# A change to a kernel

A Trainium2 kernel in raw Bass. Each change is traced through the code before it is run; then its result is given, and at the end why.

## The inputs

From the reference program:

~~~python
kernel_name = 'mk_adaln_attn_ffn_d1_seqx_r8_1f92c8'
~~~

The reference program's inputs, by name, type and shape:

~~~text
x: float32 [4, 256, 256]
cond_2048: float32 [4, 256]
L0_cond_W_ih: float32 [256, 768]
L0_cond_W_hh: float32 [256, 768]
L0_cond_b_ih: float32 [768]
L0_cond_b_hh: float32 [768]
L0_attn_w_gate: float32 [1408, 256]
L0_attn_norm_gate: float32 [256]
L0_attn_w_down: float32 [256, 704]
L0_attn_norm_down: float32 [704]
L0_ffn_gate_w: float32 [16, 256]
L0_ffn_w13: float32 [16, 352, 256]
L0_ffn_w2: float32 [16, 256, 176]
L0_ffn_sw13: float32 [704, 256]
L0_ffn_sw2: float32 [256, 352]
~~~

## The kernel

This version passes the check below. Parts that the changes do not touch are left out, as marked.

~~~python
from contextlib import ExitStack
import concourse.bass as bass
from concourse import mybir
F32 = mybir.dt.float32
F32R = mybir.dt.float32r
F16 = mybir.dt.float16
BF16 = mybir.dt.bfloat16
ALU = mybir.AluOpType
ACT = mybir.ActivationFunctionType
X = mybir.AxisListType.X
P = 128
D = 256
NC = D // P
NB = 4
T = 256
STEPS = P // NB
TILES = T // STEPS
FF = 704
FC = 6
UNITS = ((0, 256), (256, 256), (512, 192))
E, TOPK, EI = 16, 6, 176
ROWS = E * EI
SI = 2 * EI
NF = (ROWS + SI + P - 1) // P
NSH = NF - ROWS // P
ORDER = [*range(ROWS // P, NF), *range(ROWS // P)]
BLOCK = 2 * P
BLOCKS = TILES // 2
RING = 16
KK = 4
HALO = NB * (KK - 1)
WS = 256.0
MAGIC = 12582912.0
EPS_NORM, EPS_Q, QMAX = 1e-8, 1e-5, 127.0
S_HT, S_STAT, S_AMAX, S_MAG, S_Q, S_QT = 1, 2, 3, 5, 6, 7
S_UNIT = (8, 11, 14)
S_K2, S_MAG2, S_Q2, S_Q2T, S_DOWN, S_X1T = 18, 21, 22, 23, 24, 25
S_CONV, S_HALO = (26, 27, 28, 29), 30
R_LOG, R_DIFF, R_SIG, R_EXP, R_SUM, R_P, R_TOP, R_SIX, R_REP, R_SEL, R_C3, R_CT = 0, 0, 1, 2, 3, 4, 5, 6, 7, 8, 9, 11
R_EARLY = 28
M_G, M_U, M_SIG, M_T2, M_C, M_A, M_SPLIT = 0, 1, 2, 3, 3, 4, 5
M_OUT = ((7, 8, 8), (6, 6, 7), (6, 7, 8), (7, 8, 9))
WARM = {0: 3, 1: 4, 58: 4, 59: 4, 60: 3, 61: 5, 62: 5, 63: 5}
FIRST_WARM = {29: 6, 30: 12, 31: 12}
M_RESULT, M_KEEP = 6, 7
def start(j):
    return 2 + (9 * j) // 4
def at_slot(q, after, B, lo=0):
    slot = [start(j) + (after if isinstance(after, int) else after[j % 4]) for j in range(NF)]
    last = [(j, B - 1) for j in range(lo, NF) if slot[j] == q + 2 * STEPS and not (isinstance(B, int) and B == 0)]
    return last + [(j, B) for j in range(lo, NF) if slot[j] == q and not (isinstance(B, int) and B >= BLOCKS)]
def last_tile(n):
    return isinstance(n, int) and n == TILES - 1
def kept(n, B):
    return n // 2 if isinstance(n, int) else B + 1
PREP = NF + (NF + 1) // 2
PREP_EARLY = 10
PREP_AT = [*range(9, 29, 2), *[q for q in range(STEPS + 7, 3 * STEPS) if 5 <= q % STEPS < 17 or 22 <= q % STEPS < 26]][:PREP]
GROUP = 2 * P
GROUPS = T * NB // GROUP
GI_AT = 3
Q_ABS, Q_SUM, Q_RED, Q_CLIP, Q_INV, Q_DIV, Q_TERN = 0, 6, 7, 8, 9, 10, 11
# ... lines 63 to 65 left out
def adaln_kernel(nc, xT, xtok, w_ih, w_hh, condT, b_ih, b_hh, wgT, wdT, ng, nd, gwT, w13, w2, sel, idf, idb, out):
    ctx = ExitStack()
    with ctx:
        def sb(name, shape, dt):
            return ctx.enter_context(nc.sbuf_tensor(name, shape, dt))
        def pb(name, shape, dt):
            return ctx.enter_context(nc.psum_tensor(name, shape, dt))
        def sem(name):
            return ctx.enter_context(nc.semaphore(name))
        whh_hi, whh_lo = sb("whh_hi", [P, NC, 768], F16), sb("whh_lo", [P, NC, 768], F16)
        tg, td = sb("tg", [P, NC, 2 * FF], BF16), sb("td", [P, FC, D], BF16)
        identf, identb = sb("identf", [P, P], F32), sb("identb", [P, P], BF16)
# ... lines 78 to 117 left out
        def at(name, shape, dt, size):
            t = nc.alloc_sbuf_tensor_at(name, shape, dt, offset=place[0])
            place[0] += size
            return t
# ... lines 122 to 143 left out
        bR, bZ = pb("bR", [P, 512], F32), pb("bZ", [P, 512], F32)
# ... lines 145 to 149 left out
        R = bR[:, 0:RING * 8].rearrange("p (s c b) -> p s c b", s=RING, c=NC)
        Z = bZ[:, 0:RING * 8].rearrange("p (s c b) -> p s c b", s=RING, c=NC)
        N = bN[:, 0:RING * 24].rearrange("p (s c b e) -> p s c b e", s=RING, c=NC, e=3)
# ... lines 153 to 155 left out
        gi_dram = nc.dram_tensor("gi_scratch", [TILES + 1, P, STEPS * 24], F32, kind="Internal").ap()
        names = """ld_whh ld_x ld_const ld_quant x_split w_split x_hi w_hi gi_pe gi_ev gi_out gi_in0 gi_in1 gi_used
            setup zero banks_set x_low ld_w0 ld_w1 ld_x0 b_scaled whh_high h0_high whh_split
            r_ready n_ready z_ready r_done z_done n_summed n_done h_hi h_full h_lo hist_done
            q_abs q_pe q_step q_tern
            st_in0 st_in1 st_in2 prep_hi prep_lo
# ... lines 162 to 167 left out
        S = {n: sem(n) for n in names}
        block = ctx.enter_context(nc.Block())
        def some(count):
            return not isinstance(count, int) or count > 0
        def in_register(e, count):
            return count if isinstance(count, int) else e.snap(e.to_reg(count))
        def fixed(e, count):
            if isinstance(count, int):
                return count
            count = in_register(e, count)
            e.wait_ge(S["setup"], 1)
            return count
        def opened(B):
            return not (isinstance(B, int) and B >= BLOCKS)
        def flat(ap):
            return ap.rearrange("p a b -> p (a b)")
        def program(e, gru, rest):
            def half(i, par, prep=None, with_gru=True, attn=True, moe=True):
                m = 2 * i + par
                for s in range(STEPS):
                    if with_gru:
                        gru(m, par, s)
                    B, q = (i - 1, s) if par else (i - 2, STEPS + s)
                    rest(s, prep, m - 1 if attn else None, 1 - par, B if moe else None, q)
            half(0, 0, prep=0, attn=False, moe=False)
            half(0, 1, prep=1, moe=False)
            half(1, 0, prep=2, moe=False)
            half(1, 1)
            with e.Fori(2, TILES // 2) as i:
                half(i, 0)
                half(i, 1)
            half(TILES // 2, 0, with_gru=False)
            half(TILES // 2, 1, with_gru=False, attn=False)
            half(TILES // 2 + 1, 0, with_gru=False, attn=False)
            for q in range(M_RESULT + 1):
                rest(q, None, None, 0, BLOCKS, q)
        def prep_piece(prep, s):
            return PREP_AT.index(STEPS * prep + s) if prep is not None and STEPS * prep + s in PREP_AT else None
        def gi_piece(prep, s):
            k = -1 if prep is None else STEPS * prep + s - GI_AT
            return (1 + k // 12, k // 2 % 6, k % 2) if 0 <= k < 12 * (GROUPS - 1) else None
        def prep_views(k):
            if k < NF:
                return (stage[:, k % 3, :].rearrange("p (g c f) -> p g c f", g=2, c=NC), w13_hi[:, k], w13_lo[:, k])
            f = 2 * (k - NF)
            n = min(2, NF - f)
            return (stage[:, k % 3, 0:n * D].rearrange("p (f d) -> p f d", f=n), w2_hi[:, f:f + n, :], w2_lo[:, f:f + n, :])
        def released(j, B):
            return ("m_a", NF * B + j + 1) if j < NSH else ("m_t2", (NF - NSH) * B + j - NSH + 1)
        @block.sync
        def _(e):
            e.dma_start(xf[:, :, 0:GROUP], xT[:, :, 0:GROUP]).then_inc(S["ld_x0"], 16)
            e.dma_start(wf[:, :, 0:384], w_ih[:, :, 0:384]).then_inc(S["ld_w0"], 16)
            e.dma_start(wf[:, :, 384:768], w_ih[:, :, 384:768]).then_inc(S["ld_w1"], 16)
            e.dma_start(whf[:, :, :], w_hh).then_inc(S["ld_whh"], 16)
            e.dma_start(cond[:, :, :], condT).then_inc(S["ld_whh"], 16)
            e.dma_start(bias[:, 0, :], b_ih).then_inc(S["ld_whh"], 16)
            e.dma_start(bias[:, 1, :], b_hh).then_inc(S["ld_whh"], 16)
            e.dma_start(xf[:, :, GROUP:1024], xT[:, :, GROUP:1024]).then_inc(S["ld_x"], 16)
            e.dma_start(wgf[:, :, :], wgT).then_inc(S["ld_quant"], 16)
            e.dma_start(wdf[:, :, :], wdT).then_inc(S["ld_quant"], 16)
            e.dma_start(identf[:, :], idf).then_inc(S["ld_const"], 16)
            e.dma_start(identb[:, :], idb).then_inc(S["ld_const"], 16)
            e.dma_start(selb[:, :], sel).then_inc(S["ld_const"], 16)
            e.dma_start(gw[:, :, :], gwT).then_inc(S["ld_const"], 16)
            e.dma_start(ng_b[:, :], ng.broadcast_to([P, D])).then_inc(S["ld_const"], 16)
            e.dma_start(nd_b[:, :], nd.broadcast_to([P, FF])).then_inc(S["ld_const"], 16)
            def tile(dram, n):
                return dram[n] if isinstance(n, int) else dram[bass.ds(n, 1), :, :].rearrange("a p f -> (a p) f")
            def loads(m, par, gru=True, attn=True):
                if gru:
                    e.wait_ge(S["gi_used"], m)
                    e.dma_start(flat(gi[:, 1 - par, :, :]), tile(gi_dram, m + 1)).then_inc(S[f"gi_in{1 - par}"], 16)
                if attn:
                    if some(m - 2):
                        e.wait_ge(S["x1_dve"], m - 2)
                    e.dma_start(xt[:, 1 - par, :], tile(xtok, m - 1)).then_inc(S[f"xt_in{1 - par}"], 16)
            def result(B):
                e.wait_ge(S["y_done"], B + 1)
                for k in range(2):
                    e.dma_start(tile(out, 2 * B + k), yt[:, k, :]).then_inc(S["y_out"], 16)
            def prep_load(k):
                if k >= 3:
                    e.wait_ge(S["prep_lo"], k - 2)
                src = w13[:, k, :] if k < NF else w2[:, 512 * (k - NF):min(512 * (k - NF + 1), NF * D)]
                e.dma_start(stage[:, k % 3, 0:src.shape[1]], src).then_inc(S[f"st_in{k % 3}"], 16)
            for g, pieces in ((1, range(6)), (2, range(6, PREP_EARLY)), (3, range(PREP_EARLY, PREP_EARLY + 3))):
                for k in pieces:
                    prep_load(k)
                e.wait_ge(S["gi_ev"], 6 * (g + 1))
                for k in range(2):
                    o = 2 * STEPS * (g - 1) + STEPS * k
                    e.dma_start(gi_dram[2 * g + k], flat(gis[:, o:o + STEPS, :])).then_inc(S["gi_out"], 16)
                if g == 1:
                    e.wait_ge(S["gi_out"], 32)
                    loads(1, 1)
            e.dma_start(gi_dram[TILES], flat(gis[:, T - 3 * STEPS:T - 2 * STEPS, :])).then_inc(S["gi_out"], 16)
            for k in range(PREP_EARLY + 3, PREP):
                prep_load(k)
                if k == NF:
                    e.wait_ge(S["gi_out"], 16 * (TILES - 1))
                    loads(2, 0)
            loads(3, 1)
            with e.Fori(2, TILES // 2) as i:
                loads(2 * i, 0)
                loads(2 * i + 1, 1)
                result(i - 2)
            loads(TILES, 0, gru=False)
            result(2)
            result(3)
            e.wait_ge(S["y_out"], 16 * TILES)
        @block.tensor
        def _(e):
            e.wait_ge(S["zero"], 1)
            for bank in (bR, bZ, bN):
                mm = e.matmul(bank[:, :], zer[:, 0:P], zer[:, :], start=True, stop=True)
            mm.then_inc(S["banks_set"], 1)
            def project(g, m6, terms=range(3 * NC)):
                q = 6 * g + m6
                for t in terms:
                    if g == 0 and m6 % 3 == 0 and t == 0:
                        e.wait_ge(S["x_hi"], 1)
                        e.wait_ge(S["w_hi"], 1 + m6 // 3)
                    if g == 0 and m6 == 0 and t == NC:
                        e.wait_ge(S["x_split"], 1)
                    if g == 0 and m6 % 3 == 0 and t == 2 * NC:
                        e.wait_ge(S["w_split"], 1 + m6 // 3)
                    if g > 0 and m6 == 0 and t == 0:
                        e.wait_ge(S["x_low"], g)
                    if t == 0 and q > 3:
                        e.wait_ge(S["gi_ev"], q - 3)
                    (wt, xp), k = ((wh, xh), (wh, xl), (wl, xh))[t // NC], t % NC
                    mm = e.matmul(gi_banks[q % 4][:, 0:GROUP], wt[:, k, m6 * P:(m6 + 1) * P], xp[:, k, GROUP * g:GROUP * (g + 1)],
                                  start=(t == 0), stop=(t == 3 * NC - 1))
                    if t == 3 * NC - 1:
                        mm.then_inc(S["gi_pe"], 1)
            for m6 in range(6):
                project(0, m6)
            e.wait_ge(S["whh_split"], 1)
            def gate(out_of, g, wts, part):
                for c in range(NC):
                    for k in range(NC):
                        for wt in wts:
                            mm = e.matmul(out_of(c), wt[:, k, g * D + c * P:g * D + (c + 1) * P],
                                          h16[:, part, 12 * k + 2:12 * k + 12:3],
                                          start=False, stop=False, skip_group_check=True)
                return mm
            def gru(m, par, s):
                n, slot = 32 * m + s, s % RING
                r_of, z_of = lambda c: R[:, slot, c, :], lambda c: Z[:, slot, c, :]
                e.wait_ge(S["h_hi"], n + 1)
                gate(r_of, 0, (whh_hi, whh_lo), 0)
                gate(lambda c: N[:, slot, c, :, 0], 2, (whh_lo,), 0)
                e.wait_ge(S["h_lo"], n + 1)
                gate(r_of, 0, (whh_hi,), 1).then_inc(S["r_ready"], 1)
                for c in range(NC):
                    for k in range(NC):
                        mm = e.matmul(N[:, slot, c, :, 0:2].rearrange("p b e -> p e b"),
                                      whh_hi[:, k, 2 * D + c * P:2 * D + (c + 1) * P],
                                      h16[:, :, 12 * k + 2:12 * k + 12:3],
                                      start=False, stop=False, skip_group_check=True)
                mm.then_inc(S["n_ready"], 1)
                gate(z_of, 1, (whh_hi, whh_lo), 0)
                gate(z_of, 1, (whh_hi,), 1).then_inc(S["z_ready"], 1)
            def attn(s, n, npar, B):
                if s == S_HT:
                    e.wait_ge(S["hist_done"], 4 * n + 4)
                    if some(n):
                        e.wait_ge(S["x1T_act"], n)
                    for c in range(NC):
                        mm = e.transpose(bA[:, c * P:(c + 1) * P], hist[:, npar, c, :], identf[:, :])
                    mm.then_inc(S["ht_pe"], 1)
                if s == S_QT:
                    e.wait_ge(S["q_dve"], n + 1)
                    for c in range(NC):
                        mm = e.transpose(bA16[:, c * P:(c + 1) * P], qb[:, c * P:(c + 1) * P], identb[:, :])
                    mm.then_inc(S["qT_pe"], 1)
                for u, (off, w) in enumerate(UNITS):
                    if s == S_UNIT[u]:
                        if u == 0:
                            e.wait_ge(S["qT_act"], n + 1)
                            e.wait_ge(S["q_tern"], 6)
                        else:
                            e.wait_ge(S["v_dve"], 3 * n + u)
                        for g in range(2):
                            for k in range(NC):
                                mm = e.matmul(bA[:, 256 * g:256 * g + w], qT[:, k, :], tg[:, k, FF * g + off:FF * g + off + w],
                                              start=(k == 0), stop=(k == NC - 1))
                        mm.then_inc(S["gu_pe"], 1)
                if s == S_Q2T:
                    e.wait_ge(S["q2_dve"], n + 1)
                    for c in range(FC):
                        w = min(P, FF - c * P)
                        mm = e.transpose(bA16[0:w, c * P:(c + 1) * P], q2b[:, c * P:c * P + w], identb[:, :])
                    mm.then_inc(S["q2T_pe"], 1)
                if s == S_DOWN:
                    e.wait_ge(S["q2T_act"], n + 1)
                    for c in range(FC):
                        w = min(P, FF - c * P)
                        mm = e.matmul(bA[:, 0:D], q2T[0:w, c, :], td[0:w, c, :], start=(c == 0), stop=(c == FC - 1))
                    mm.then_inc(S["down_pe"], 1)
                if s == S_X1T:
                    e.wait_ge(S["x1_dve"], n + 1)
                    for c in range(NC):
                        mm = e.transpose(bA[:, c * P:(c + 1) * P], x1[:, npar, c * P:(c + 1) * P], identf[:, :])
                    mm.then_inc(S["x1T_pe"], 1)
            def keep_warm(count):
                for _ in range(count):
                    e.matmul(bM[1][:, 0:256], identb[:, :], tg[:, 0, 0:256], start=True, stop=True)
            def logits(t, B):
                e.wait_ge(S["conv_sum"], 3 * (2 * B + 1 + t))
                if some((NF - NSH) * B):
                    e.wait_ge(S["m_t2"], (NF - NSH) * B)
                for c in range(NC):
                    mm = e.matmul(bM[0][:, t * E:(t + 1) * E], xc[:, c, t * P:(t + 1) * P], gw[:, c, :],
                                  start=(c == 0), stop=(c == NC - 1))
                mm.then_inc(S["r_log"], 1)
            def moe(q, B):
                if q in WARM and not (isinstance(B, int) and B >= BLOCKS - 1):
                    if q == min(w for w in WARM if w >= STEPS):
                        e.wait_ge(S["m_t2"], (NF - NSH) * (B + 1) - 1)
                    keep_warm(WARM[q])
                if q == R_LOG and opened(B):
                    logits(1, B)
                if q == R_CT and opened(B):
                    count = fixed(e, B + 1)
                    e.wait_ge(S["r_c3"], count)
                    if some(NF * B):
                        e.wait_ge(S["m_a"], NF * B)
                    for t in range(2):
                        mm = e.transpose(bC16[0:48, t * P:(t + 1) * P], c3[:, t, :], identb[:, :])
                    mm.then_inc(S["r_cT"], 1)
                for stage_at, gu, done in ((M_G, 0, "m_g"), (M_U, 1, "m_u")):
                    for j, B_ in at_slot(q, stage_at, B):
                        f, bank = ORDER[j], bM[j % 2]
                        if gu == 0 and j == 0:
                            e.wait_ge(S["xhi_act"], B_ + 1)
                            e.wait_ge(S["xlo_pool"], B_ + 1)
                            e.wait_ge(S["prep_lo"], PREP)
                            e.wait_ge(S["r_d"], B_ + 1)
                        if gu == 0 and j >= 2:
                            name, count = released(j - 2, B_)
                            e.wait_ge(S[name], count)
                        terms = [(wt, xp, k) for wt, xp in ((w13_hi, xc_hi), (w13_lo, xc_hi), (w13_hi, xc_lo)) for k in range(NC)]
                        for t, (wt, xp, k) in enumerate(terms):
                            mm = e.matmul(bank[:, 256 * gu:256 * gu + 256], wt[:, f, gu, k, :], xp[:, k, :],
                                          start=(t == 0), stop=(t == len(terms) - 1))
                        mm.then_inc(S[done], 1)
                for j, B_ in at_slot(q, M_C, B, NSH):
                    if (j - NSH) % 2 == 0:
                        if j == NSH:
                            e.wait_ge(S["r_cT_act"], B_ + 1)
                        else:
                            e.wait_ge(S["m_a"], NF * B_ + j)
                        for d in range(2):
                            mm = e.matmul(bC[:, 256 * d:256 * d + 256], selb[:, (j + d - NSH) * P:(j + d - NSH + 1) * P], cT[:, :],
                                          start=True, stop=True)
                        mm.then_inc(S["m_c"], 1)
                for piece, wt in enumerate((w2_hi, w2_lo, w2_hi)):
                    for j, B_ in at_slot(q, [o[piece] for o in M_OUT], B):
                        if piece == 0:
                            if j == 0 and some(B_):
                                e.wait_ge(S["y_done"], B_)
                            e.wait_ge(S["m_hi"], NF * B_ + j + 1)
                        if piece == 2:
                            e.wait_ge(S["m_lo"], NF * B_ + j + 1)
                        part = act_lo if piece == 2 else act_hi
                        for t in range(2):
                            mm = e.matmul(bO[:, t * D:(t + 1) * D], part[:, j % 2, t * P:(t + 1) * P], wt[:, ORDER[j], :],
                                          start=(j == 0 and t == 0 and piece == 0), stop=(j == NF - 1 and piece == 2),
                                          skip_group_check=True)
                        if piece == 2:
                            mm.then_inc(S["m_o"], 1)
            def rest(s, prep, n, npar, B, q):
                if prep == 1 and s == 0:
                    e.wait_ge(S["ld_const"], 96)
                if gi_piece(prep, s):
                    g, m6, second = gi_piece(prep, s)
                    project(g, m6, range(3 * second, 3 * second + 3))
                if prep == 0 and s == Q_SUM:
                    e.wait_ge(S["q_abs"], 6)
                    e.wait_ge(S["setup"], 1)
                    e.matmul(bA[:, 0:6], ones[:, :], qp[:, :], start=True, stop=True).then_inc(S["q_pe"], 1)
                if prep == 2 and s in FIRST_WARM:
                    keep_warm(FIRST_WARM[s])
                if n is not None:
                    attn(s, n, npar, B)
                if B is not None:
                    moe(q, B)
                if n is not None and npar == 1 and s == R_EARLY:
                    logits(0, kept(n, B))
            program(e, gru, rest)
        @block.scalar
        def _(e):
            e.wait_ge(S["zero"], 3)
            e.activation(junk[:, 0:1], h_mul[:, 0, 0:1], ACT.Sigmoid)
            e.wait_ge(S["ld_x0"], 16)
            e.activation(xh[:, :, 0:GROUP], xf[:, :, 0:GROUP], ACT.Copy).then_inc(S["x_hi"], 1)
# ... lines 466 to 470 left out
            def projected(g, m6):
                q = 6 * g + m6
                dst = gi[:, :, :, 4 * m6:4 * m6 + 4].rearrange("p t s b -> p (t s) b") if g == 0 else \
                    gis[:, 2 * STEPS * (g - 1):2 * STEPS * g, 4 * m6:4 * m6 + 4]
                e.wait_ge(S["gi_pe"], q + 1)
                e.activation(dst, gi_banks[q % 4][:, 0:GROUP].rearrange("p (s b) -> p s b", b=NB),
                             ACT.Identity, scale=WS, bias=bsc[:, 0, m6:m6 + 1]).then_inc(S["gi_ev"], 1)
            for m6 in range(6):
                projected(0, m6)
            def gru(m, par, s):
                n, slot = 32 * m + s + 1, s % RING
                e.wait_ge(S["r_ready"], n)
                e.activation(n_mul[:, :, 2], flat(R[:, slot, :, :]), ACT.Sigmoid, scale=1 / WS).then_inc(S["r_done"], 1)
                e.wait_ge(S["z_ready"], n)
                e.activation(h_mul[:, :, 2], flat(Z[:, slot, :, :]), ACT.Sigmoid, scale=1 / WS).then_inc(S["z_done"], 1)
                e.wait_ge(S["n_summed"], n)
                e.activation(steps[:, slot, 1:25].rearrange("p (a b) -> p a b", b=3)[:, :, 0:3:2],
                             n_sum[:, :, 2:3].broadcast_to([P, 8, 2]), ACT.Tanh, scale=1 / WS).then_inc(S["n_done"], 1)
            def attn(s, n, npar):
                if s == S_STAT:
                    e.wait_ge(S["ht_pe"], n + 1)
                    e.activation(junk[:, :], bA[:, 0:D], ACT.Square, accum_out=sm[:, SS:SS + 1]).then_inc(S["sq_act"], 1)
                if s == S_QT:
                    e.wait_ge(S["qT_pe"], n + 1)
                    e.activation(flat(qT[:, :, :]), bA16[:, 0:D], ACT.Copy).then_inc(S["qT_act"], 1)
                for u, (off, w) in enumerate(UNITS):
                    if s == S_UNIT[u] + 1:
                        if some(3 * n + u):
                            e.wait_ge(S["gt_dve"], 3 * n + u)
                        e.wait_ge(S["gu_pe"], 3 * n + u + 1)
                        e.activation(sg[:, 0:w], bA[:, 0:w], ACT.Sigmoid, scale=sm[:, OSC:OSC + 1]).then_inc(S["sg_act"], 1)
                    if s == S_UNIT[u] + 3:
                        e.wait_ge(S["v_dve"], 3 * n + u + 1)
                        e.activation(junk[:, 0:w], v[:, off:off + w], ACT.Square,
                                     accum_out=sm[:, SS2 + u:SS2 + u + 1]).then_inc(S["sq2_act"], 1)
                if s == S_Q2T:
                    e.wait_ge(S["q2T_pe"], n + 1)
                    last = FF - (FC - 1) * P
                    e.activation(flat(q2T[:, 0:FC - 1, :]), bA16[:, 0:(FC - 1) * P], ACT.Copy)
                    e.activation(q2T[0:last, FC - 1, :], bA16[0:last, (FC - 1) * P:FC * P], ACT.Copy).then_inc(S["q2T_act"], 1)
                if s == S_X1T:
                    if some(n):
                        e.wait_ge(S["conv_tap"], 4 * n)
                    e.wait_ge(S["x1T_pe"], n + 1)
                    e.activation(x1T[:, :, HALO + npar * P:HALO + npar * P + P], bA[:, 0:D].rearrange("p (c t) -> p c t", c=NC),
                                 ACT.Copy).then_inc(S["x1T_act"], 1)
                if s == S_HALO and npar == 1 and not last_tile(n):
                    e.wait_ge(S["conv_tap"], 4 * n + 4)
                    e.activation(x1T[:, :, 0:HALO], x1T[:, :, BLOCK:BLOCK + HALO], ACT.Copy).then_inc(S["halo_act"], 1)
            def moe(q, B):
                if q == 0 and opened(B):
                    e.wait_ge(S["conv_sum"], 3 * (2 * B + 2))
                    if some(NF * B):
                        e.wait_ge(S["m_u"], NF * B)
                    e.activation(xc_hi[:, :, :], xc[:, :, :], ACT.Copy).then_inc(S["xhi_act"], 1)
                if q == R_SIG and opened(B):
                    e.wait_ge(S["r_d"], B + 1)
                    e.activation(rt[:, 1, :, 0:E], rt[:, 0, :, 0:E], ACT.Sigmoid)
                    e.activation(rt[:, 2, :, 0:E], rt[:, 0, :, 0:E], ACT.Sigmoid, scale=-1.0).then_inc(S["r_sig"], 1)
                if q == R_CT and opened(B):
                    e.wait_ge(S["r_cT"], B + 1)
                    e.activation(cT[:, :], bC16[0:48, 0:BLOCK], ACT.Copy).then_inc(S["r_cT_act"], 1)
                for j, B_ in at_slot(q, M_SIG, B):
                    if some(NF * B_ + max(0, j - 2)):
                        e.wait_ge(S["m_lo"], NF * B_ + max(0, j - 2))
                    e.wait_ge(S["m_u"], NF * B_ + j + 1)
                    e.activation(act[:, j % 3, :], bM[j % 2][:, 0:256], ACT.Sigmoid).then_inc(S["m_sig"], 1)
                for j, B_ in at_slot(q, M_SPLIT, B):
                    if some(NF * B_ + max(0, j - 1)):
                        e.wait_ge(S["m_o"], NF * B_ + max(0, j - 1))
                    e.wait_ge(S["m_a"], NF * B_ + j + 1)
                    e.activation(act_hi[:, j % 2, :], act[:, j % 3, :], ACT.Copy).then_inc(S["m_hi"], 1)
            def rest(s, prep, n, npar, B, q):
                if prep == 0 and s < 2 * (GROUPS - 1) and s % 2 == 0:
                    if s == 0:
                        e.wait_ge(S["ld_x"], 16)
                    cols = slice(GROUP * (1 + s // 2), GROUP * (2 + s // 2))
                    e.activation(xh[:, :, cols], xf[:, :, cols], ACT.Copy).then_inc(S["x_hi"], 1)
                if gi_piece(prep, s) and gi_piece(prep, s)[2]:
                    projected(*gi_piece(prep, s)[:2])
                k = prep_piece(prep, s)
                if k is not None:
                    if k == 0:
                        e.wait_ge(S["x_low"], GROUPS - 1)
                        e.wait_ge(S["w_split"], 2)
                        e.wait_ge(S["whh_split"], 1)
                    if k == PREP_EARLY:
                        e.wait_ge(S["gi_pe"], 6 * GROUPS)
                    if k == NF:
                        e.wait_ge(S["q_tern"], 6)
                        e.wait_ge(S["gi_out"], 16 * (TILES - 1))
                    e.wait_ge(S[f"st_in{k % 3}"], 16 * (k // 3 + 1))
                    src, hi, _ = prep_views(k)
                    e.activation(hi, src, ACT.Copy).then_inc(S["prep_hi"], 1)
                if n is not None:
                    attn(s, n, npar)
                if B is not None:
                    moe(q, B)
            program(e, gru, rest)
        @block.vector
        def _(e):
            e.memset(zer[:, :], 0.0).then_inc(S["zero"], 1)
            e.memset(n_mul[:, :, :], 0.0)
            e.memset(h_mul[:, :, :], 0.0)
            e.memset(h16[:, :, :], 0.0)
            e.memset(tmpl[:, :, :], 0.0)
            e.memset(x1T[:, :, 0:HALO], 0.0)
            e.memset(rt[:, 4, :, E:E + 2], -1.0)
            e.memset(steps[:, :, :], 0.0).then_inc(S["zero"], 1)
            e.wait_ge(S["zero"], 2)
            e.memset(n_mul[:, :, 1], 1.0)
            e.memset(h_mul[:, :, 1], -1.0).then_inc(S["zero"], 1)
            e.wait_ge(S["x_hi"], 1)
            e.tensor_tensor(xl[:, :, 0:GROUP], xf[:, :, 0:GROUP], xh[:, :, 0:GROUP].bitcast(F32), ALU.subtract).then_inc(S["x_split"], 1)
            for k in range(2):
                cols = slice(384 * k, 384 * k + 384)
                e.wait_ge(S["w_hi"], k + 1)
                e.tensor_tensor(wl[:, :, cols], wf[:, :, cols], wh[:, :, cols].bitcast(F32), ALU.subtract).then_inc(S["w_split"], 1)
            e.wait_ge(S["ld_whh"], 64)
            e.tensor_scalar(whh_hi[:, :, :], whf[:, :, :], WS, None, ALU.mult).then_inc(S["whh_high"], 1)
            e.wait_ge(S["whh_high"], 1)
            e.scalar_tensor_tensor(whh_lo[:, :, :], whf[:, :, :], WS, whh_hi[:, :, :], ALU.mult, ALU.subtract).then_inc(S["whh_split"], 1)
            h_at = lambda ap: ap.rearrange("p (c b) -> p c b", c=NC)
            e.tensor_copy(h_at(steps[:, 0, 2:25:3]), cond[:, :, :])
            e.tensor_copy(h_at(h16[:, 0, 2:24:3]), cond[:, :, :]).then_inc(S["h0_high"], 1)
            e.wait_ge(S["h0_high"], 1)
            e.tensor_tensor(h_at(h16[:, 1, 2:24:3]), cond[:, :, :], h_at(h16[:, 0, 2:24:3]), ALU.subtract)
            e.wait_ge(S["b_scaled"], 2)
            for c in range(NC):
                e.tensor_scalar(tmpl[:, 4 * c:4 * c + 4, 0], n_mul[:, 0:4, 1], bsc[:, 1, 4 + c:5 + c], None, ALU.mult)
            e.tensor_scalar(tmpl[:, :, 1], n_mul[:, :, 0], 0.0, None, ALU.mult).then_inc(S["zero"], 1)
            e.wait_ge(S["zero"], 4)
            e.wait_ge(S["banks_set"], 1)
            e.wait_ge(S["gi_ev"], 6)
            def seed(which, par, s):
                src, o, r = gi[:, par if s < STEPS else 1 - par], s % STEPS, s % RING
                if which == 0:
                    return e.tensor_copy(R[:, r:r + 8].rearrange("p s c b -> p s (c b)"), src[:, o:o + 8, 0:8])
                if which == 1:
                    e.tensor_copy(N[:, r:r + 8, :, :, 2].rearrange("p s c b -> p s (c b)"), src[:, o:o + 8, 16:24])
                    return e.tensor_copy(N[:, r:r + 8, :, :, 0:2].rearrange("p s c b e -> p s (c b) e"),
                                         tmpl[:, :, :].rearrange("p (a f) e -> p a f e", a=1).broadcast_to([P, 8, 8, 2]))
                return e.tensor_copy(Z[:, r:r + 8].rearrange("p s c b -> p s (c b)"), src[:, o:o + 8, 8:16])
            seed(0, 0, 0)
            seed(1, 0, 0).then_inc(S["h_hi"], 1)
            seed(2, 0, 0).then_inc(S["h_lo"], 1)
            def gru(m, par, s):
                n, slot, nxt = 32 * m + s + 1, s % RING, (s + 1) % RING
                if s % 8 == 0:
                    if some(4 * m + s // 8 - 1):
                        e.wait_ge(S["hist_done"], 4 * m + s // 8 - 1)
                e.wait_ge(S["r_done"], n)
                e.wait_ge(S["n_ready"], n)
                e.tensor_tensor_scan(flat(n_sum[:, :, :]), flat(n_mul[:, :, :]), N[:, slot].rearrange("p c b e -> p (c b e)"),
                                     0.0, ALU.mult, ALU.add).then_inc(S["n_summed"], 1)
                if s % 8 == 0:
                    if s == STEPS - 8:
                        if some(8 * m + 8 * par):
                            e.wait_ge(S[f"gi_in{1 - par}"], 8 * m + 8 * par)
                    seed(0, par, s + 8)
                if s % 8 == 1:
                    seed(1, par, s + 7)
                if s % 8 == 2:
                    e.wait_ge(S["z_done"], n)
                    last = seed(2, par, s + 6)
                    if s == STEPS - 14:
                        last.then_inc(S["gi_used"], 1)
                e.wait_ge(S["n_done"], n)
                e.wait_ge(S["z_done"], n)
                row, nrow = steps[:, slot, 1:25], steps[:, nxt, 0:24]
                e.tensor_tensor_scan(h16[:, 0, :], flat(h_mul[:, :, :]), row, 0.0, ALU.mult, ALU.add).then_inc(S["h_hi"], 1)
                e.tensor_tensor_scan(nrow, flat(h_mul[:, :, :]), row, 0.0, ALU.mult, ALU.add).then_inc(S["h_full"], 1)
                e.wait_ge(S["h_full"], n)
                e.tensor_tensor(h16[:, 1, 2:24:3], steps[:, nxt, 2:25:3], h16[:, 0, 2:24:3], ALU.subtract).then_inc(S["h_lo"], 1)
            def quant(s):
                src = lambda j: wgf[:, j, :] if j < 4 else wdf[:, j - 4, :]
                if Q_ABS <= s < Q_ABS + 6:
                    if s == Q_ABS:
                        e.wait_ge(S["ld_quant"], 32)
                    e.tensor_reduce(qp[:, s:s + 1], src(s), X, ALU.add, apply_absolute_value=True).then_inc(S["q_abs"], 1)
                if s == Q_RED:
                    e.wait_ge(S["q_pe"], 1)
                    e.tensor_reduce(qm[:, 0:1], bA[:, 0:4], X, ALU.add)
                    e.tensor_reduce(qm[:, 1:2], bA[:, 4:6], X, ALU.add).then_inc(S["q_step"], 1)
                if s == Q_CLIP:
                    e.wait_ge(S["q_step"], 1)
                    e.tensor_scalar(qc[:, 0, 0:1], qm[:, 0:1], 1.0 / (2 * FF * D), EPS_Q, ALU.mult, ALU.max)
                    e.tensor_scalar(qc[:, 0, 1:2], qm[:, 1:2], 1.0 / (FF * D), EPS_Q, ALU.mult, ALU.max).then_inc(S["q_step"], 1)
                if s == Q_INV:
                    e.wait_ge(S["q_step"], 2)
                    e.reciprocal(qc[:, 1, :], qc[:, 0, :]).then_inc(S["q_step"], 1)
                if s == Q_DIV:
                    e.tensor_scalar(qc[:, 2, :], qc[:, 0, :], 1.0 / QMAX, None, ALU.mult).then_inc(S["q_step"], 1)
                if Q_TERN <= s < Q_TERN + 18:
                    o = s - Q_TERN
                    j, step = o // 3, o % 3
                    w = src(j)
                    e.wait_ge(S["q_step"], 4 + 2 * j + step)
                    if step == 0:
                        which = 0 if j < 4 else 1
                        e.tensor_scalar(w, w, qc[:, 1, which:which + 1], MAGIC, ALU.mult, ALU.add).then_inc(S["q_step"], 1)
                    elif step == 1:
                        e.tensor_scalar(w, w, MAGIC, 1.0, ALU.subtract, ALU.min).then_inc(S["q_step"], 1)
                    else:
                        dst = tg[:, j // 2, (j % 2) * FF:(j % 2) * FF + FF] if j < 4 else flat(td[:, 3 * (j - 4):3 * (j - 4) + 3, :])
                        e.tensor_scalar(dst, w, -1.0, None, ALU.max).then_inc(S["q_tern"], 1)
            def attn(s, n, npar, B):
                if s == S_STAT:
                    e.wait_ge(S["sq_act"], n + 1)
                    e.tensor_tensor(hw[:, :], bA[:, 0:D], ng_b[:, :], ALU.mult).then_inc(S["hw_dve"], 1)
                if s == S_AMAX:
                    e.wait_ge(S["hw_dve"], n + 1)
                    e.tensor_reduce(sm[:, AM:AM + 1], hw[:, :], X, ALU.max, apply_absolute_value=True).then_inc(S["amax_dve"], 1)
                if s == S_MAG:
                    e.wait_ge(S["k_pool"], n + 1)
                    e.tensor_scalar(hw[:, :], hw[:, :], sm[:, K1:K1 + 1], MAGIC, ALU.mult, ALU.add).then_inc(S["mag_dve"], 1)
                if s == S_Q:
                    e.wait_ge(S["mag_dve"], n + 1)
                    if some(n):
                        e.wait_ge(S["qT_pe"], n)
                    e.tensor_scalar(qb[:, :], hw[:, :], MAGIC, None, ALU.subtract).then_inc(S["q_dve"], 1)
                for u, (off, w) in enumerate(UNITS):
                    if s == S_UNIT[u] + 1:
                        e.wait_ge(S["sg_act"], 3 * n + u + 1)
                        e.tensor_tensor(v[:, off:off + w], bA[:, 0:w], sg[:, 0:w], ALU.mult).then_inc(S["gt_dve"], 1)
                    if s == S_UNIT[u] + 2:
                        e.wait_ge(S["gt_dve"], 3 * n + u + 1)
                        e.tensor_tensor(v[:, off:off + w], bA[:, 256:256 + w], v[:, off:off + w], ALU.mult).then_inc(S["v_dve"], 1)
                    if s == S_UNIT[u] + 4:
                        e.wait_ge(S["vw_pool"], 3 * n + u + 1)
                        e.tensor_reduce(sm[:, AM2 + u:AM2 + u + 1], v[:, off:off + w], X, ALU.max,
                                        apply_absolute_value=True).then_inc(S["max2_dve"], 1)
                if s == S_MAG2:
                    e.wait_ge(S["k2_pool"], n + 1)
                    e.tensor_scalar(v[:, :], v[:, :], sm[:, K2:K2 + 1], MAGIC, ALU.mult, ALU.add).then_inc(S["mag2_dve"], 1)
                if s == S_Q2:
                    e.wait_ge(S["mag2_dve"], n + 1)
                    if some(n):
                        e.wait_ge(S["q2T_pe"], n)
                    e.tensor_scalar(q2b[:, :], v[:, :], MAGIC, None, ALU.subtract).then_inc(S["q2_dve"], 1)
                if s == S_DOWN:
                    e.wait_ge(S[f"xt_in{npar}"], 8 * n - 8 * npar + 16)
                    if some(kept(n, B)):
                        e.wait_ge(S["x1_kept"], kept(n, B))
                    e.wait_ge(S["down_pe"], n + 1)
                    e.scalar_tensor_tensor(x1[:, npar, :], bA[:, 0:D], sm[:, OSC2:OSC2 + 1], xt[:, npar, :],
                                           ALU.mult, ALU.add).then_inc(S["x1_dve"], 1)
                if s in S_CONV and last_tile(n):
                    k = s - S_CONV[0]
                    for c in range(NC):
                        src = x1T[:, c, npar * P + NB * k:npar * P + NB * k + P]
                        dst = xc[:, c, npar * P:npar * P + P]
                        if k == 0:
                            if c == 0:
                                e.wait_ge(S["x1T_act"], n + 1)
                                e.wait_ge(S["xlo_pool"], kept(n, B))
                                e.wait_ge(S["r_log"], 2 * kept(n, B))
                            e.tensor_scalar(dst, src, cond[:, c, k:k + 1], None, ALU.mult).then_inc(S["conv_last"], 1)
                        else:
                            e.wait_ge(S["conv_last"], NC * (k - 1) + c + 1)
                            ins = e.scalar_tensor_tensor(dst, src, cond[:, c, k:k + 1], dst, ALU.mult, ALU.add)
                            if k < KK - 1:
                                ins.then_inc(S["conv_last"], 1)
                            elif c == NC - 1:
                                ins.then_inc(S["conv_sum"], KK - 1)
            def result(B):
                e.wait_ge(S["m_o"], NF * (B + 1))
                e.wait_ge(S["x1_kept"], B + 1)
                e.tensor_tensor(flat(yt[:, :, :]), bO[:, :], flat(x1b[:, :, :]), ALU.add).then_inc(S["y_done"], 1)
            def by_token(k):
                return rs[:, k, :].rearrange("p (t a) -> p t a", a=1).broadcast_to([P, 2, E])
            def moe(q, B):
                logits = bM[0][:, 0:2 * E].rearrange("p (t e) -> p t e", t=2)
                if q == M_RESULT and not (isinstance(B, int) and B == 0):
                    result(B - 1)
                if q == STEPS - 1 and opened(B):
                    if some(32 * B):
                        e.wait_ge(S["y_out"], 32 * B)
                if q == R_DIFF and opened(B):
                    e.wait_ge(S["r_log"], 2 * (B + 1))
                    e.tensor_reduce(rs[:, 0, :], logits, X, ALU.max).then_inc(S["r_max"], 1)
# ... lines 752 to 804 left out
            def rest(s, prep, n, npar, B, q):
                if prep == 0:
                    quant(s)
                if prep == 1 and s == 0:
                    e.wait_ge(S["ld_const"], 96)
                if n is not None:
                    attn(s, n, npar, B)
                if B is not None:
                    moe(q, B)
# ... lines 814 to 827 left out
            def gru(m, par, s):
                if s % 8 == 7:
                    count = fixed(e, 32 * m + s + 1)
                    e.wait_ge(S["h_full"], count)
                    if some(m - 1):
                        e.wait_ge(S["ht_pe"], m - 1)
                    first = (s - 6) % RING
                    runs = ((first, 8),) if first + 8 <= RING else ((first, RING - first), (0, 8 - (RING - first)))
                    t = NB * (s - 7)
                    for r, cnt in runs:
                        ins = e.tensor_copy(hist[:, par, :, t:t + NB * cnt].rearrange("p c (s b) -> p c s b", b=NB),
                                            steps[:, r:r + cnt, 2:25:3].rearrange("p s (c b) -> p c s b", c=NC))
                        t += NB * cnt
                    ins.then_inc(S["hist_done"], 1)
# ... lines 842 to 962 left out
def kernel(x, cond_2048, L0_cond_W_ih, L0_cond_W_hh, L0_cond_b_ih, L0_cond_b_hh, L0_attn_w_gate, L0_attn_norm_gate,
# ... lines 964 to 971 left out
    def by_chunk(a):
        return f(a.reshape(-1, P, a.shape[1]).transpose(1, 0, 2))
# ... lines 974 to 986 left out
    sel = np.tile(np.repeat(np.eye(E), EI, axis=1), (3, 1)).astype(ml_dtypes.bfloat16)
# ... lines 988 to 998 left out
    aps = {n: nc.dram_tensor(f"in_{n}", a.shape, mybir.dt.from_np(a.dtype), kind="ExternalInput").ap() for n, a in ins.items()}
    out = nc.dram_tensor("out_0", (TILES, P, D), F32, kind="ExternalOutput").ap()
# ... lines 1001 to 1005 left out
~~~

## The check

Each version is built for the chip and then run in the instruction-level simulator with its race detector on. The run must end, and the outputs must be finite and agree with the reference within bounds. A version can fail by a data race, a semaphore race, a deadlock, NaN or inf, wrong values, a read of memory that it has not written, or a refusal by the build. The simulator fills memory that was never written with NaN and refuses most reads of bytes that still belong to an earlier tile.

## Change 1, to the kernel above

~~~diff
--- before.py
+++ after.py
@@ -304,8 +304,8 @@
             for m6 in range(6):
                 project(0, m6)
             e.wait_ge(S["whh_split"], 1)
-            def gate(out_of, g, wts, part):
-                for c in range(NC):
+            def gate(out_of, g, wts, part, chunks=range(NC)):
+                for c in chunks:
                     for k in range(NC):
                         for wt in wts:
                             mm = e.matmul(out_of(c), wt[:, k, g * D + c * P:g * D + (c + 1) * P],
@@ -318,6 +318,7 @@
                 e.wait_ge(S["h_hi"], n + 1)
                 gate(r_of, 0, (whh_hi, whh_lo), 0)
                 gate(lambda c: N[:, slot, c, :, 0], 2, (whh_lo,), 0)
+                gate(z_of, 1, (whh_hi, whh_lo), 0, chunks=(0,))
                 e.wait_ge(S["h_lo"], n + 1)
                 gate(r_of, 0, (whh_hi,), 1).then_inc(S["r_ready"], 1)
                 for c in range(NC):
@@ -327,7 +328,7 @@
                                       h16[:, :, 12 * k + 2:12 * k + 12:3],
                                       start=False, stop=False, skip_group_check=True)
                 mm.then_inc(S["n_ready"], 1)
-                gate(z_of, 1, (whh_hi, whh_lo), 0)
+                gate(z_of, 1, (whh_hi, whh_lo), 0, chunks=(1,))
                 gate(z_of, 1, (whh_hi,), 1).then_inc(S["z_ready"], 1)
             def attn(s, n, npar, B):
                 if s == S_HT:
@@ -612,8 +613,8 @@
                                          tmpl[:, :, :].rearrange("p (a f) e -> p a f e", a=1).broadcast_to([P, 8, 8, 2]))
                 return e.tensor_copy(Z[:, r:r + 8].rearrange("p s c b -> p s (c b)"), src[:, o:o + 8, 8:16])
             seed(0, 0, 0)
+            seed(2, 0, 0).then_inc(S["h_lo"], 1)
             seed(1, 0, 0).then_inc(S["h_hi"], 1)
-            seed(2, 0, 0).then_inc(S["h_lo"], 1)
             def gru(m, par, s):
                 n, slot, nxt = 32 * m + s + 1, s % RING, (s + 1) % RING
                 if s % 8 == 0:
~~~

### Trace

1. The hunks in order.
   - `gate` takes a new keyword `chunks=range(NC)`, replacing the fixed loop over `c`. It touches no buffer.
   - Tensor queue, `gru`: a call for Z chunk 0 with `h16` part 0 (bank `bZ`, `whh_hi`, `whh_lo`) is added before the `h_lo` wait.
   - Tensor queue, `gru`: the later hi-part Z call is cut to `chunks=(1,)`.
   - Vector queue, start-up: `seed(2, 0, 0)` with its `h_lo` increment moves ahead of `seed(1, 0, 0)` with its `h_hi` increment.

2. Is every Z product still issued exactly once? NC = 256 // 128 = 2. Chunk 0 early gives 2 k × 2 weights = 4 matmuls, and chunk 1 late gives 4, for 8 as before. The part-1 call keeps the default and adds 4 more. Unchanged callers get `range(2)`. Within each chunk the order stays hi part, then lo part, so the fp32 sum does not even change its rounding order. `z_ready` still hangs on the last matmul of the part-1 call, once per step. The count closes.

3. Start-up, step 0. The tensor queue waits `h_hi >= 1`, then writes R slot 0, N slot 0 and now Z slot 0. Could the Z seed still be pending? The vector queue runs `seed(0)`, `seed(2).then_inc(h_lo)`, `seed(1).then_inc(h_hi)`. The Trainium skill states that the vector queue is strict FIFO and that a next op that is not held starts before the pipe empties. The danger in that warning is a following vector reader of fresh data; here the reader is on another engine and waits for the completion of a later vector instruction. `seed(1)` is itself two copies, so the increment sits two full instructions behind the Z copy. `seed(0)`, which carries no increment, is covered by the same `h_hi`. With the old order the Z seed would have followed the `h_hi` increment and met the new matmuls in `bZ`; the moved line prevents exactly that.

4. Does moving the `h_lo` increment expose `h16` part 1? Its first value comes from `tensor_tensor(h_at(h16[:, 1, ...]))`, before `e.wait_ge(S["zero"], 4)`, whose fourth increment is a later vector instruction. So part 1 is finished before any seed starts. The tensor queue waits `h_lo >= 1`, met once, and only by `seed(2)`, because the next `h_lo` increment needs `r_done`, hence `r_ready`, which follows that wait. No other increment can meet it. `gi` is read after `gi_ev >= 6` in either seed order.

5. Later Z seeds. At s = 2 the vector engine waits `z_done >= 3`, then `seed(2, par, 8)` writes slots 8..15, and only afterwards issues the `h_hi` scan raising it to 4. The tensor queue first touches slot 8 at step 8, after `h_hi >= 9`. At s = 10, slots 0..7 are seeded for steps 16..23; at s = 26, slots 0..7 again, from `gi[1 - par]`, for the next tile. Each is six steps early.

6. Bank collisions are by bank, not slot, so can the seed copy at s = 2 overlap the early matmuls of step 3? Those wait for `h_hi >= 4`, whose scan follows the seed copy and also `n_done`. In the other direction, the seed waits `z_done >= 3`, which follows `z_ready`, raised by the last Z matmul of step 2. Both sides are fenced.

7. Can the scalar read `flat(Z[:, slot, :, :])` of step n overlap the early Z matmuls of step n + 1? The vector queue has `e.wait_ge(S["z_done"], n)` before the scan that increments `h_hi`. The read is complete before the matmul's wait can pass, at step 0, at a middle step and in tile 7 alike.

8. Does the early call read `h16` part 0 too soon or too long? It needs only `h_hi`. The next overwrite of part 0 waits `z_done`, behind all matmuls of the step. Meanwhile the `h_lo` subtraction only reads part 0, so the overlap there is read against read.

9. Accumulate bits: the `banks_set` matmuls with `start=True` over all 512 columns of `bZ` set them, and the seeds wait for `banks_set`. All gate matmuls use `start=False`, so no bit is cleared by interleaving Z with R and N, which are separate tensors `bR`, `bZ`, `bN`. The lines defining `bN` and `gi_banks` are left out. The new Z writes fall among `gi_banks` use only at the granularity they already did.

10. Cycle check: the early matmuls add no wait. `r_ready` is issued slightly later, but depends on nothing that needs it. Operands are the same fp16 views, legal for the tensor engine. WHH parts are covered by `whh_split`.

11. Weighing: the riskiest access is the Z chunk 0 write under `h_hi` alone. At start-up it is closed by `seed(1, 0, 0).then_inc(S["h_hi"], 1)` now following the Z seed, and in steady state by `e.wait_ge(S["z_done"], n)` ahead of the `h_hi` scan. No fault is found, so the version is expected to pass.

Verdict before the run: it passes the check (chance of passing: 95 in 100).

### Result

The version passed the check. It also gave the right result on a Trainium2 chip.

## Why change 1 passed

A near version failed with a data race:

~~~text
PsumBankConflict: PSUM bank conflict (core 0): PE WRITE(bZ) and the earlier DVE WRITE(bZ) both use PSUM bank 1, partitions 0-31, and nothing orders them: the earlier instruction is DVE instruction #25 and engine PE is only synchronized with DVE instructions through #24.
Prior Instruction I-11491 : DVE TensorCopy out=[dt.float32@bZ_set:[[512, 128], [1, 64]]] in=[dt.float32@gi_set+8:[[1536, 128], [24, 8], [1, 8]]]  update:S[h_lo]++1
[cut]
~~~

From that version to this one:

~~~diff
--- before.py
+++ after.py
@@ -614,6 +614,6 @@
                 return e.tensor_copy(Z[:, r:r + 8].rearrange("p s c b -> p s (c b)"), src[:, o:o + 8, 8:16])
             seed(0, 0, 0)
+            seed(2, 0, 0).then_inc(S["h_lo"], 1)
             seed(1, 0, 0).then_inc(S["h_hi"], 1)
-            seed(2, 0, 0).then_inc(S["h_lo"], 1)
             def gru(m, par, s):
                 n, slot, nxt = 32 * m + s + 1, s % RING, (s + 1) % RING
~~~

The early call `gate(z_of, 1, (whh_hi, whh_lo), 0, chunks=(0,))` writes `bZ` after only `h_hi >= n + 1`. Before the change, every Z matmul also followed the `h_lo` wait, so a Z seed carrying `h_lo` was covered.

The weak place is step 0. `seed(2, 0, 0)` now precedes `seed(1, 0, 0).then_inc(S["h_hi"], 1)`, so `h_hi = 1` comes from a later instruction of the in-order Vector queue and covers the Z seed.

The near version kept the seed last. Its message names DVE #25, a copy into `bZ` updating `h_lo`, while PE was synchronized only through #24. By the code order, #24 is the copy that increments `h_hi`. The moved line is the whole difference.

The deciding rule is in the message and the Trainium skill's PSUM page: accesses of two engines to one PSUM bank and quadrant must be ordered. The skill says the chip does not arbitrate such a collision.

In later steps, `e.wait_ge(S["z_done"], n)` precedes the scan that increments `h_hi`. Each later Z seed also precedes that scan, so the early matmuls are ordered after both the sigmoid read and the reseed.

The trace in hindsight. The forecast was right. Step 3 decided it, predicting the fault of the old seed order that the near version's message shows. Steps 5 to 7 close the steady state, and their semaphore values and slots recount correctly.

Step 4 is false in "Its first value comes from" the `tensor_tensor`: `e.memset(h16[:, :, :], 0.0)` writes those bytes earlier. The subtraction supplies the first residual, and the ordering drawn from it stands.

Step 9 rests partly on left-out lines: the definitions of `bN` and `gi_banks`, and its remark on granularity is a guess. The simulator pass shows no reported conflict there. The chip run gave the right result.

To carry over. When a matmul is moved ahead of one of two semaphore waits, check which wait covered the seed of its PSUM bank, at start-up as well as in the loop. Unless another wait, a drain or a barrier orders it, the seed must come no later in its in-order queue than the engine instruction (not a nop) that raises the wait still in front.
